# A change to a kernel

A Trainium2 kernel in raw Bass. Each change is traced through the code before it is run; then its result is given, and at the end why.

## The inputs

From the reference program:

~~~python
kernel_name = 'mk_xattn_seq_d4_seqx_r8_68c3e7'
~~~

The reference program's inputs, by name, type and shape:

~~~text
x: float32 [32, 64, 256]
ctx_2048: float32 [32, 64, 256]
mask_1x1xSxS2_fc1: float32 [1, 1, 64, 64]
mask_Bx1xSxS2_ff1: float32 [32, 1, 64, 64]
mask_BxS2_ik0: int32 [32, 64]
L0_xattn_ln1_s: float32 [256]
L0_xattn_ln1_b: float32 [256]
L0_xattn_w_qkv: float32 [256, 768]
L0_xattn_b_qkv: float32 [768]
L0_xattn_w_ao: float32 [256, 256]
L0_xattn_b_ao: float32 [256]
L0_xattn_ln2_s: float32 [256]
L0_xattn_ln2_b: float32 [256]
L0_xattn_w_q: float32 [256, 256]
L0_xattn_b_q: float32 [256]
L0_xattn_w_kv: float32 [256, 512]
L0_xattn_b_kv: float32 [512]
L0_xattn_w_co: float32 [256, 256]
L0_xattn_b_co: float32 [256]
L0_xattn_ln3_s: float32 [256]
L0_xattn_ln3_b: float32 [256]
L0_xattn_w1: float32 [256, 1024]
L0_xattn_b1: float32 [1024]
L0_xattn_w2: float32 [1024, 256]
L0_xattn_b2: float32 [256]
L1_xattn_q_w: float32 [256, 256]
L1_xattn_q_b: float32 [256]
L1_xattn_kv_w: float32 [256, 512]
L1_xattn_kv_b: float32 [512]
L1_xattn_out_w: float32 [256, 256]
L1_xattn_out_b: float32 [256]
L1_xattn_postnorm_w: float32 [256]
L1_xattn_mlp_w1: float32 [256, 1024]
L1_xattn_mlp_b1: float32 [1024]
L1_xattn_mlp_w2: float32 [1024, 256]
L1_xattn_mlp_b2: float32 [256]
L2_xattn_ln1_scale: float32 [256]
L2_xattn_ln1_offset: float32 [256]
L2_xattn_wq1: float32 [256, 2048]
L2_xattn_bq1: float32 [2048]
L2_xattn_wk1: float32 [256, 2048]
L2_xattn_bk1: float32 [2048]
L2_xattn_wv1: float32 [256, 2048]
L2_xattn_bv1: float32 [2048]
L2_xattn_wo1: float32 [2048, 256]
L2_xattn_bo1: float32 [256]
L2_xattn_bias_k1: float32 [1, 1, 16, 128]
L2_xattn_bias_v1: float32 [1, 1, 16, 128]
L2_xattn_ln2_scale: float32 [256]
L2_xattn_ln2_offset: float32 [256]
L2_xattn_wq2: float32 [256, 2048]
L2_xattn_bq2: float32 [2048]
L2_xattn_wk2: float32 [256, 2048]
L2_xattn_bk2: float32 [2048]
L2_xattn_wv2: float32 [256, 2048]
L2_xattn_bv2: float32 [2048]
L2_xattn_wo2: float32 [2048, 256]
L2_xattn_bo2: float32 [256]
L2_xattn_bias_k2: float32 [1, 1, 16, 128]
L2_xattn_bias_v2: float32 [1, 1, 16, 128]
L2_xattn_ln_mlp_scale: float32 [256]
L2_xattn_ln_mlp_offset: float32 [256]
L2_xattn_w_fc1: float32 [256, 1024]
L2_xattn_b_fc1: float32 [1024]
L2_xattn_w_fc2: float32 [1024, 256]
L2_xattn_b_fc2: float32 [256]
L3_xattn_ln1_w: float32 [256]
L3_xattn_ln1_b: float32 [256]
L3_xattn_ln2_w: float32 [256]
L3_xattn_ln2_b: float32 [256]
L3_xattn_maa_x: float32 [256]
L3_xattn_maa_w1: float32 [256, 160]
L3_xattn_maa_w2: float32 [5, 32, 256]
L3_xattn_maa_stack: float32 [5, 256]
L3_xattn_time_decay: float32 [256]
L3_xattn_decay_w1: float32 [256, 64]
L3_xattn_decay_w2: float32 [64, 256]
L3_xattn_faaaa: float32 [32, 8]
L3_xattn_Wr: float32 [256, 256]
L3_xattn_Wk: float32 [256, 256]
L3_xattn_Wv: float32 [256, 256]
L3_xattn_Wg: float32 [256, 256]
L3_xattn_Wo: float32 [256, 256]
L3_xattn_gn_w: float32 [256]
L3_xattn_gn_b: float32 [256]
L3_xattn_ffn_maa_k: float32 [256]
L3_xattn_ffn_maa_r: float32 [256]
L3_xattn_ffn_Wk: float32 [256, 256]
L3_xattn_ffn_Wr: float32 [256, 256]
L3_xattn_ffn_Wv: float32 [256, 256]
~~~

## The kernel

This version passes the check below. Parts that the changes do not touch are left out, as marked.

~~~python
import numpy as np
from contextlib import ExitStack
import concourse.bass as bass
from concourse import mybir
F32 = mybir.dt.float32
I32 = mybir.dt.int32
ALU = mybir.AluOpType
ACT = mybir.ActivationFunctionType
AX = mybir.AxisListType
BATCH, SEQ, DIM = 32, 64, 256
P = 128
PER_TILE = P // SEQ
# ... lines 13 to 17 left out
HEADS, HEAD = 16, 16
# ... lines 19 to 24 left out
        self.sem, self.engine, self.per_round, self.n = sem, engine, per_round, 0
# ... lines 26 to 32 left out
        through = i if self.loop_pass is None else self.loop_pass
# ... lines 34 to 76 left out
WIDE = 128
L2_VECTOR_LINKS = HEADS * 4
L2_WEIGHTS = {}
for _a in (1, 2):
    L2_WEIGHTS |= {f"l2_wo{_a}": (HEADS * WIDE, DIM)}
for _a in (1, 2):
    L2_WEIGHTS |= {f"l2_wv{_a}": (DIM, HEADS * WIDE), f"l2_wq{_a}": (DIM, HEADS * WIDE), f"l2_wk{_a}": (DIM, HEADS * WIDE)}
    COLS[f"l2_bq{_a}"] = (f"L2_xattn_bq{_a}", 0, HEADS * WIDE)
    COLS[f"l2_bk{_a}"] = (f"L2_xattn_bk{_a}", 0, HEADS * WIDE)
    COLS[f"l2_bv{_a}"] = (f"L2_xattn_bv{_a}", 0, HEADS * WIDE)
    COLS[f"l2_bias_k{_a}"] = (f"L2_xattn_bias_k{_a}", 0, HEADS * WIDE)
    COLS[f"l2_bias_v{_a}"] = (f"L2_xattn_bias_v{_a}", 0, HEADS * WIDE)
# ... lines 89 to 211 left out
def decode_and_resample(nc, x_in, ctx, self_mask, cross_mask, key_mask, x_mid, x_out, w0, w1, probs_memory, pT_memory,
                        constants_in, weights_in, start_loads, next_loads, col, row, ident, parity):
    with ExitStack() as held:
        semaphores, running = [], ExitStack()
        def sb(name, shape, dtype=F32):
            return held.enter_context(nc.sbuf_tensor("f_" + name, shape, dtype))
# ... lines 218 to 255 left out
        bank = [held.enter_context(nc.psum_tensor(f"f_bank{b}", [P, BANK], F32)) for b in range(8)]
# ... lines 257 to 261 left out
        mask1_loaded, set_up, ones_ready = sem("mask1_loaded"), sem("set_up"), sem("ones_ready")
# ... lines 263 to 278 left out
        DECODER, LAST = TILES // 2, TILES - 1
# ... lines 280 to 289 left out
        def rows_of(dram, job):
            first = job % DECODER * JOB
            return dram[first:first + JOB, :].rearrange("(u p) d -> p u d", p=P)
# ... lines 293 to 361 left out
        def _(pool):
            nc.gpsimd.memset(minus_half[:], -0.5).then_inc(set_up, 1)
            for s in range(SIDES):
                nc.gpsimd.memset(values_of[s][:], 0.0).then_inc(set_up, 1)
            pool.wait_ge(set_up, 1 + SIDES)
            for s in range(SIDES):
                for e in range(2):
                    nc.gpsimd.memset(vp[s][e * SEQ:(e + 1) * SEQ, :, :, e, HEAD:HEAD + 1], 1.0).then_inc(set_up, 1)
            pool.wait_ge(set_up, 1 + 3 * SIDES)
            for s in range(SIDES):
                nc.gpsimd.memset(key_bias[s][:, :, SEQ:], 0.0).then_inc(set_up, 1)
# ... lines 373 to 406 left out
        def _(act):
# ... lines 408 to 427 left out
            def values(a):
                def step(j):
                    s = j % SIDES
                    if (j, a) == (0, 0):
                        act.wait_ge(set_up, SET_UP)
                    act.wait_ge(filled[3], turn[3][f"vv{a}:{j:x}"])
                    for e in range(2):
                        half = slice(e * SEQ, (e + 1) * SEQ)
                        last = nc.scalar.activation(vp[s][half, :, :, e, 0:HEAD],
                                                    bank[3][half, :].rearrange("k (b h d) -> k b h d", b=4, h=PAIRS), ACT.Copy)
# ... lines 438 to 445 left out
            def probs_transposed(a, u):
                def step(j):
                    q = 2 * u
                    act.wait_ge(filled[4 + q], turn[4 + q][f"tp{a}{q}:{j:x}"])
                    nc.scalar.activation(pT0[ring(f"ss{a}", j)][:, u, 0:PAIRS // 2, :], group[q][:].rearrange("k (j q) -> k j q", q=P),
                                         ACT.Copy).then_inc(evacuated[4 + q], 1)
# ... lines 452 to 471 left out
            def latents_transposed(j):
                s = j % SIDES
                act.wait_ge(filled[0], turn[0][f"Lt:{j:x}"])
                nc.scalar.activation(srcT[s][:, :, :, 1, :].rearrange("f c b t -> f (c b) t"),
                                     bank[0][:].rearrange("f (m t) -> f m t", t=SEQ), ACT.Copy).then_inc(evacuated[0], 1)
# ... lines 477 to 483 left out
            def resampler_values(u):
                def step(j):
                    s = j % SIDES
                    act.wait_ge(filled[3], turn[3][f"Vv{u}:{j:x}"])
                    nc.scalar.activation(v[s][:, 2 * u:2 * u + 2, :, 0:HEAD].rearrange("k b h d -> k (b h) d"),
                                         bank[3][:].rearrange("k (m d) -> k m d", d=HEAD), ACT.Copy).then_inc(evacuated[3], 1)
# ... lines 490 to 496 left out
            def resampler_probs_transposed(u, q):
                def step(j):
                    act.wait_ge(filled[4 + q], turn[4 + q][f"Tp{u}{q}:{j:x}"])
                    nc.scalar.activation(pT1[ring(f"Ss{u}", j)][:, 4 * q:4 * q + 4, :], group[q][:].rearrange("k (j q) -> k j q", q=P),
                                         ACT.Copy).then_inc(evacuated[4 + q], 1)
# ... lines 502 to 530 left out
        def _(dve):
# ... lines 532 to 662 left out
            def mask_bias(j):
                s = j % SIDES
                dve.wait_ge(mask_loaded[s], masks_loaded(j))
                dve.wait_ge(set_up, SET_UP)
# ... lines 667 to 733 left out
            for a in range(2):
                steps |= {f"ke{a}": keys(a), f"sh{a}": lambda j, a=a: add_bias(a, j), f"re{a}": add_residual(a)}
                steps |= {f"mk{a}{g}": mask_scores(a, g) for g in range(4)}
                for u in range(2):
                    steps |= {f"sj{a}{u}": lambda j, a=a, u=u: shift(a, u, j), f"pt{a}{2 * u + 1}": probs_transposed(a, u),
                              f"no{a}{u}": normalise(1 + u, f"at{a}{u}", u)}
# ... lines 740 to 746 left out
        def _(pe):
# ... lines 748 to 750 left out
            def tokens_transposed(source, step):
                takes(0, step)
                for c in range(DC):
                    for u in range(2):
                        last = nc.tensor.transpose(bank[0][:, (2 * c + u) * P:(2 * c + u + 1) * P], source[:, u, c * P:(c + 1) * P], ident)
# ... lines 756 to 762 left out
            def context(name):
                def step(j):
                    pe.wait_ge(c_loaded[j % SIDES], loads(j))
                    if j == 0:
                        pe.wait_ge(*constants_in["ident"])
                    tokens_transposed(c_tile[j % SIDES], f"{name}:{j:x}")
                return step
            def normed(name, norm):
                def step(j):
                    pe.wait_ge(xn_ready, xn_turn[f"{norm}:{j:x}"])
                    if j == 0:
                        pe.wait_ge(*constants_in["ident"])
# ... lines 775 to 811 left out
            def scores(a):
                def step(j):
# ... lines 814 to 818 left out
                    for g in range(4):
                        rows = slice(32 * g, 32 * g + 32)
# ... lines 821 to 828 left out
            def transpose_probs(a, q):
                def step(j):
                    u, half = divmod(q, 2)
# ... lines 832 to 834 left out
                    for i in range(PAIRS // 2):
                        g, c = divmod(half * (PAIRS // 2) + i, DC)
                        last = nc.tensor.transpose(group[q][:, i * P:(i + 1) * P], probs0[r][:, u, g, 2 * c:2 * c + 2, :], ident)
                    last.then_inc(filled[4 + q], 1)
                return step
            def attend(a, u):
                def step(j):
# ... lines 842 to 845 left out
                    takes(1 + u, f"at{a}{u}:{j:x}")
# ... lines 847 to 936 left out
            def resampler_scores(u):
                def step(j):
# ... lines 939 to 944 left out
                    for g in range(4):
                        rows = slice(32 * g, 32 * g + 32)
# ... lines 947 to 954 left out
            def resampler_transpose_probs(u, q):
                def step(j):
                    pe.wait_ge(p_ready, p_turn[f"Ex{u}{q // 2}:{j:x}"])
                    takes(4 + q, f"Tp{u}{q}:{j:x}")
                    for i in range(4):
                        last = nc.tensor.transpose(group[q][:, i * P:(i + 1) * P], probs1[ring(f"Ss{u}", j)][:, q, i, :], ident)
# ... lines 961 to 984 left out
            for a in range(2):
                steps |= {f"kk{a}": project_keys(a), f"qq{a}": project_queries(a), f"vv{a}": project_values(a), f"ss{a}": scores(a),
                          f"ta{a}": transpose_attended(f"ta{a}", f"at{a}0", f"at{a}1"), f"yy{a}": project_out(f"yy{a}", f"ta{a}", wo[a])}
                steps |= {f"tp{a}{q}": transpose_probs(a, q) for q in range(4)}
                steps |= {f"at{a}{u}": attend(a, u) for u in range(2)}
# ... lines 990 to 998 left out
class Normed:
    def __init__(self, nc, sb, sem, x_tile, ps_x, scale_of, bias_of, ident):
        self.nc, self.x_tile, self.ps_x, self.scale_of, self.bias_of, self.ident = nc, x_tile, ps_x, scale_of, bias_of, ident
# ... lines 1002 to 1012 left out
        self.rstd_ready = sem("rstd_ready")
        self.xn_ready = sem("xn_ready")
        self.xT_in_psum = sem("xT_in_psum")
        self.hT_ready = sem("hT_ready")
    def variances(self, dve, r):
        nc = self.nc
        dve.wait_ge(self.x_loaded, count(r, 1, 0) * 16)
        for u in range(2):
            nc.vector.bn_stats(self.stats[u][:], self.x_tile[:, u, :]).then_inc(self.norm_step, 1)
        for u in range(2):
            dve.wait_ge(self.norm_step, count(r, 4, u))
            nc.vector.memset(self.pad[u][:], 0.0)
            nc.vector.bn_aggr(self.mean_var[u][:], self.stats[u][:]).then_inc(self.norm_step, 1)
        for u in range(2):
            dve.wait_ge(self.norm_step, count(r, 4, 2 + u))
            nc.vector.tensor_scalar(self.var_eps[u][:], self.mean_var[u][:, 1:2], LN_EPS, None, ALU.add
                                    ).then_inc(self.var_ready, 1)
    def inverse_deviations(self, pool, r):
        for u in range(2):
            pool.wait_ge(self.var_ready, count(r, 2, u))
            self.nc.gpsimd.tensor_tensor(self.rstd[u][:], self.var_eps[u][:], self.minus_half[:], ALU.pow
                                         ).then_inc(self.rstd_ready, 1)
    def normalised(self, dve, r):
        for u in range(2):
            dve.wait_ge(self.rstd_ready, count(r, 2, u))
            self.nc.vector.tensor_scalar(self.xn[:, u, :], self.x_tile[:, u, :], self.mean_var[u][:, 0:1], self.rstd[u][:],
                                         ALU.subtract, ALU.mult).then_inc(self.xn_ready, 1)
    def transposed(self, pe, r):
        for u in range(2):
            pe.wait_ge(self.xn_ready, count(r, 2, u))
            for c in range(DC):
                last = self.nc.tensor.transpose(self.ps_x[:, (c * 2 + u) * P:(c * 2 + u + 1) * P],
                                                self.xn[:, u, c * P:(c + 1) * P], self.ident)
        last.then_inc(self.xT_in_psum, 1)
    def scaled(self, act, r):
        act.wait_ge(self.xT_in_psum, count(r, 1, 0))
        for c in range(DC):
            last = self.nc.scalar.activation(self.hT[:, c, :], self.ps_x[:, c * 2 * P:(c + 1) * 2 * P], ACT.Identity,
                                             bias=self.bias_of(c), scale=self.scale_of(c))
        last.then_inc(self.hT_ready, 1)
def wide_attention(nc, a, x_in, ctx, x_out, w, wo_in, col, row, ident, prefetch=None):
    with ExitStack() as held:
        semaphores, running = [], ExitStack()
        def sb(name, shape, dtype=F32):
            return held.enter_context(nc.sbuf_tensor(f"l2a{a}_" + name, shape, dtype))
        def sem(name):
            semaphores.append(held.enter_context(nc.semaphore(f"l2a{a}_" + name)))
            return semaphores[-1]
        def bank(name):
            return held.enter_context(nc.psum_tensor(f"l2a{a}_ps_" + name, [P, BANK], F32))
        ROUND = 2 * P
        NU, NB = 2, PER_TILE
        PAIR = HEADS // 2
        KEYS = SEQ + 1
        ONES = 2 * HEADS
        scale = WIDE ** -0.5
        wq, wk, wv, wo = (w[f"l2_{n}{a + 1}"] for n in ("wq", "wk", "wv", "wo"))
        x_tile = sb("x_tile", [P, 2, DIM])
        c_tile = sb("c_tile", [P, 2, DIM])
        one = sb("one", [P, 1])
        cT = sb("cT", [P, DC, ROUND])
        qT = sb("qT", [P, 2, ROUND])
        kT = sb("kT", [P, 2, NB * NU, KEYS])
        v = [[sb(f"v{g}{b}", [P, 4 * WIDE]) for b in range(NB)] for g in range(2)]
        exps = sb("exps", [P, 2 * NU, KEYS])
        probs = sb("probs", [P, 2 * NU, SEQ])
        row_max = sb("row_max", [P, 2 * NU])
        shift = sb("shift", [P, 2 * NU])
        row_sum = sb("row_sum", [P, 2 * NU])
# ... lines 1082 to 1094 stand in the diff
        set_up = sem("set_up")
        gap_ready = sem("gap_ready")
        folded_in_psum = sem("folded_in_psum")
        folded_ready = sem("folded_ready")
        vector_step = sem("vector_step")
        cT_in_psum = sem("cT_in_psum")
        cT_ready = sem("cT_ready")
        q_in_psum, q_ready = sem("q_in_psum"), sem("q_ready")
        k_in_psum, k_ready = sem("k_in_psum"), sem("k_ready")
        learned_key_ready = sem("learned_key_ready")
        v_in_psum, v_ready = sem("v_in_psum"), sem("v_ready")
        s_in_psum = sem("s_in_psum")
        shift_ready = sem("shift_ready")
        exp_ready = sem("exp_ready")
        p_ready = sem("p_ready")
        learned_ready = sem("learned_ready")
        pT_in_psum, pT_ready = sem("pT_in_psum"), sem("pT_ready")
        o_in_psum, o_ready = sem("o_in_psum"), sem("o_ready")
        learnedT_in_psum, learnedT_ready = sem("learnedT_in_psum"), sem("learnedT_ready")
        y_in_psum = sem("y_in_psum")
        y_ready = sem("y_ready")
        sums_read = sem("sums_read")
        res_b_ready = sem("res_b_ready")
        def rows_of(dram, first):
            return dram[bass.ds(first, ROUND), :].rearrange("(u p) d -> p u d", p=P)
        def per_pair(i, p):
            return count(i, PAIR, p)
        def value_event(i, g, b):
            return count(i, 2 * 4, g * 2 + b)
        def slots(engine, slot, end):
            def body(i, more):
                def pair(p):
                    if p < PAIR:
                        return i, p
                    return (i + 1, p - PAIR) if more else None
                for j in range(PAIR):
                    slot(i, j, pair(j + 2), pair(j + 1), (i, j), more)
                end(i, more)
            slot(0, -2, (0, 0), None, None, True)
            slot(0, -1, (0, 1), (0, 0), None, True)
            with engine.Fori(0, ROUNDS - 1) as i:
                body(i, True)
            body(ROUNDS - 1, False)
        def value_block(i, j, more):
            g, b = divmod(j + 3, 2)
            if g < 4:
                return i, g, b
            return (i + 1, g - 4, b) if more else None
        block = running.enter_context(nc.Block())
        @block.sync
        def _(sp):
            sp.dma_start(c_tile[:], rows_of(ctx, 0)).then_inc(c_loaded, 16)
            sp.dma_start(x_tile[:], rows_of(x_in, 0)).then_inc(x_loaded, 16)
            sp.sem_inc(stored, 16)
            if prefetch:
                prefetch(sp)
            with sp.Fori(0, ROUNDS - 1) as i:
                sp.wait_ge(cT_in_psum, count(i, 1, 0))
                sp.nop()
                sp.dma_start(c_tile[:], rows_of(ctx, i * ROUND + ROUND)).then_inc(c_loaded, 16)
                sp.wait_ge(res_b_ready, count(i, 2, 1))
                sp.wait_ge(norm.xn_ready, count(i, 2, 1))
                sp.nop()
                sp.dma_start(x_tile[:], rows_of(x_in, i * ROUND + ROUND)).then_inc(x_loaded, 16)
                sp.wait_ge(y_ready, count(i, 2, 1))
                sp.nop()
                sp.dma_start(rows_of(x_out, i * ROUND), y_out[:]).then_inc(stored, 16)
            sp.wait_ge(y_ready, 2 * ROUNDS)
            sp.dma_start(rows_of(x_out, (ROUNDS - 1) * ROUND), y_out[:]).then_inc(stored, 16)
            sp.wait_ge(stored, 16 * (ROUNDS + 1))
        @block.gpsimd
        def _(pool):
            nc.gpsimd.memset(norm.minus_half[:], -0.5).then_inc(set_up, 1)
            nc.gpsimd.memset(one[:], 1.0).then_inc(set_up, 1)
# ... lines 1169 to 1178 stand in the diff
                nc.gpsimd.tensor_tensor(kT[:, :, :, SEQ], col(f"l2_bias_k{a + 1}", 2 * p, 2).unsqueeze(2).to_broadcast([P, 2, NB * NU]),
                                        one[:].unsqueeze(1).to_broadcast([P, 2, NB * NU]), ALU.mult).then_inc(learned_key_ready, 1)
            def learned_probability(i, p):
                pool.wait_ge(exp_ready, count(i, 4 * PAIR, 4 * p + 3))
                pool.wait_ge(p_ready, per_pair(i, p))
                if p == 0 and (not isinstance(i, int) or i):
                    pool.wait_ge(learnedT_in_psum, count(i - 1, 1, 0))
                nc.gpsimd.tensor_tensor(learned[:, :, 2 * p:2 * p + 2].rearrange("q u h -> q h u"),
                                        exps[:, :, SEQ].rearrange("q (h u) -> q h u", u=NU),
                                        inv_sum[:].rearrange("q (h u) -> q h u", u=NU), ALU.mult).then_inc(learned_ready, 1)
            def residual(i):
                pool.wait_ge(sums_read, count(i, 1, 0))
                pool.wait_ge(x_loaded, count(i, 1, 0) * 16)
                for u in range(2):
                    nc.gpsimd.tensor_tensor(res_b[:, u, :], x_tile[:, u, :], row[f"l2_bo{a + 1}"], ALU.add).then_inc(res_b_ready, 1)
            def slot(i, j, made, attended, projected, more):
                if j == 0:
                    residual(i)
                if made:
                    learned_key(*made)
                    learned_probability(*made)
                if j == 3 and more:
                    norm.inverse_deviations(pool, i + 1)
            slots(pool, slot, lambda i, more: None)
        @block.scalar
        def _(act):
            def queries(i, p):
                act.wait_ge(q_in_psum, per_pair(i, p))
                for n in range(2):
                    last = nc.scalar.activation(qT[:, n, :], ps_q[:, n * ROUND:(n + 1) * ROUND], ACT.Identity,
                                                bias=col(f"l2_bq{a + 1}", 2 * p + n), scale=1.0)
                last.then_inc(q_ready, 1)
            def values(i, g, b):
                act.wait_ge(v_in_psum, value_event(i, g, b))
                nc.scalar.activation(v[g % 2][b][:], ps_v[:], ACT.Copy).then_inc(v_ready, 1)
            def exponentials(i, p):
                act.wait_ge(shift_ready, per_pair(i, p))
                for m in range(2 * NU):
                    nc.scalar.activation(exps[:, m, :], ps_s[:, m * KEYS:(m + 1) * KEYS], ACT.Exp, bias=shift[:, m:m + 1], scale=scale,
# ... lines 1218 to 1230 stand in the diff
                    queries(*made)
                if j == 5 and more:
                    norm.scaled(act, i + 1)
                if made:
                    exponentials(*made)
                if attended:
                    attended_out(*attended)
                if j == PAIR - 2:
                    learned_transposed(i)
                block_of = value_block(i, j, more)
                if block_of:
                    values(*block_of)
            norm.scaled(act, 0)
            values(0, 0, 0)
            slots(act, slot, lambda i, more: None)
        @block.vector
        def _(dve):
            links = Links(vector_step, dve, 2 * PAIR)
            def context(r):
                dve.wait_ge(cT_in_psum, count(r, 1, 0))
                for c in range(DC):
                    last = nc.vector.tensor_copy(cT[:, c, :].rearrange("f (b u t) -> f u b t", b=NB, u=NU),
                                                 ps_v[:, c * ROUND:(c + 1) * ROUND].rearrange("f (u b t) -> f u b t", b=NB, u=NU))
                last.then_inc(cT_ready, 1)
            def keys(i, p):
                dve.wait_ge(k_in_psum, per_pair(i, p))
                for n in range(2):
                    last = nc.vector.tensor_scalar(kT[:, n, :, 0:SEQ], ps_k[:, n * ROUND:(n + 1) * ROUND].rearrange("d (m k) -> d m k", k=SEQ),
                                                   col(f"l2_bk{a + 1}", 2 * p + n), None, ALU.add)
                last.then_inc(k_ready, 1)
            def maxima(i, p):
                dve.wait_ge(s_in_psum, per_pair(i, p))
                before = (i, p - 1) if p else (i - 1, PAIR - 1)
                links.begin(2 * p)
                links.mark(nc.vector.tensor_reduce(row_max[:], ps_s[:, 0:2 * NU * KEYS].rearrange("q (m k) -> q m k", k=KEYS), AX.X, ALU.max))
                links.wait(i)
                if p or not isinstance(i, int) or i:
                    dve.wait_ge(learned_ready, per_pair(*before))
                nc.vector.tensor_scalar(shift[:], row_max[:], -scale, None, ALU.mult).then_inc(shift_ready, 1)
            def normalise(i, p):
                dve.wait_ge(exp_ready, count(i, 4 * PAIR, 4 * p + 3))
                links.begin(2 * p + 1)
                links.mark(nc.vector.reciprocal(inv_sum[:], row_sum[:]))
                links.wait(i)
                nc.vector.tensor_tensor(probs[:], exps[:, :, 0:SEQ], inv_sum[:].unsqueeze(2).to_broadcast([P, 2 * NU, SEQ]), ALU.mult
                                        ).then_inc(p_ready, 1)
            def probs_transposed(i, p):
# ... lines 1278 to 1284 stand in the diff
                dve.wait_ge(res_b_ready, count(i, 2, 1))
                dve.wait_ge(stored, (i + 1) * 16)
                for u in range(2):
                    last = nc.vector.tensor_tensor(y_out[:, u, :], ps_y[:, u * DIM:(u + 1) * DIM], res_b[:, u, :], ALU.add)
                    last.then_inc(y_ready, 1)
                dve.wait_ge(y_ready, count(i, 2, 1))
                dve.sem_inc(sums_read, 1)
            def slot(i, j, made, attended, projected, more):
                if made:
                    keys(*made)
                if j == 5 and more:
                    context(i + 1)
                if attended:
                    probs_transposed(*attended)
                if made:
                    maxima(*made)
                    normalise(*made)
                if j == 2 and more:
                    dve.wait_ge(norm.xT_in_psum, count(i, 1, 0))
                    norm.variances(dve, i + 1)
# ... lines 1305 to 1311 stand in the diff
                    dve.sem_inc(sums_read, 1)
            dve.wait_ge(set_up, 3)
            gap_columns = value_gap[:].rearrange("p h m -> p (h m)")
            bias_v, bv = (col(f"l2_bias_v{a + 1}", 0, HEADS), col(f"l2_bv{a + 1}", 0, HEADS))
            nc.vector.tensor_tensor(gap_columns[:, 0:(HEADS - 1) * (ONES + 2) + 1:ONES + 2], bias_v, bv, ALU.subtract
                                    ).then_inc(gap_ready, 1)
            nc.vector.tensor_copy(gap_columns[:, ONES:HEADS * (ONES + 1):ONES + 1], bv).then_inc(gap_ready, 1)
            norm.variances(dve, 0)
            norm.normalised(dve, 0)
            context(0)
            slots(dve, slot, lambda i, more: add_residual(i))
        @block.tensor
        def _(pe):
            def context(r):
                pe.wait_ge(c_loaded, count(r, 1, 0) * 16)
                for c in range(DC):
                    for u in range(2):
                        last = nc.tensor.transpose(ps_v[:, c * ROUND + u * P:c * ROUND + (u + 1) * P],
                                                   c_tile[:, u, c * P:(c + 1) * P], ident)
                last.then_inc(cT_in_psum, 1)
            def project(ps, weights, p, moving, ready):
                for n in range(2):
                    h = 2 * p + n
                    for k in range(DC):
                        last = nc.tensor.matmul(ps[:, n * ROUND:(n + 1) * ROUND], weights[:, k, h * WIDE:(h + 1) * WIDE], moving[:, k, :],
                                                start=(k == 0), stop=(k == DC - 1))
                last.then_inc(ready, 1)
            def values(i, g, b):
                if (g, b) == (0, 0):
                    pe.wait_ge(cT_ready, count(i, 1, 0))
                else:
                    pe.wait_ge(v_ready, value_event(i, g, b) - 1)
                for k in range(DC):
                    last = nc.tensor.matmul(ps_v[:], cT[:, k, b * P:(b + 1) * P],
                                            wv[:, k, g * 4 * WIDE:(g + 1) * 4 * WIDE],
                                            start=(k == 0), stop=(k == DC - 1))
                last.then_inc(v_in_psum, 1)
            def scores(i, p):
                pe.wait_ge(q_ready, per_pair(i, p))
                pe.wait_ge(k_ready, per_pair(i, p))
                pe.wait_ge(learned_key_ready, per_pair(i, p))
                for n in range(2):
                    for u in range(NU):
                        m = n * NU + u
                        for b in range(NB):
                            last = nc.tensor.matmul(ps_s[b * SEQ:(b + 1) * SEQ, m * KEYS:(m + 1) * KEYS],
                                                    qT[:, n, u * P + b * SEQ:u * P + (b + 1) * SEQ], kT[:, n, b * NU + u, :],
                                                    start=True, stop=True)
                last.then_inc(s_in_psum, 1)
            def transpose_probs(i, p):
                pe.wait_ge(p_ready, per_pair(i, p))
                for n in range(2):
                    last = nc.tensor.transpose(ps_p[:, n * P:(n + 1) * P], probs[:, n * NU:(n + 1) * NU, :].rearrange("q u k -> q (u k)"), ident)
                last.then_inc(pT_in_psum, 1)
            def attend(i, p):
                g, first = divmod(2 * p, 4)
                pe.wait_ge(pT_ready, per_pair(i, p))
                if first == 0:
# ... lines 1370 to 1378 stand in the diff
                    pe.wait_ge(sums_read, count(i, 1, 0))
                pe.wait_ge(o_ready, per_pair(i, p))
                for n in range(2):
                    for u in range(NU):
                        nc.tensor.matmul(ps_y[:, u * DIM:(u + 1) * DIM], oT[:, n, u].rearrange("d b q -> d (b q)"), wo[:, 2 * p + n, :],
                                         start=(p == 0 and n == 0 and u == 0), stop=False, skip_group_check=True)
# ... lines 1385 to 1391 stand in the diff
                for u in range(2):
                    last = nc.tensor.matmul(ps_y[:, u * DIM:(u + 1) * DIM], learnedT[:, u, :], gap_out[:],
                                            start=False, stop=True, skip_group_check=True)
                last.then_inc(y_in_psum, 1)
            def slot(i, j, made, attended, projected, more):
                if made:
                    if made[1] == 0:
                        pe.wait_ge(norm.hT_ready, count(made[0], 1, 0))
                    project(ps_k, wk, made[1], cT, k_in_psum)
                    project(ps_q, wq, made[1], hT, q_in_psum)
                if j == 5 and more:
                    pe.wait_ge(v_ready, value_event(i, 3, 1))
                    context(i + 1)
                    norm.transposed(pe, i + 1)
                if j == PAIR - 1 and attended:
                    pe.wait_ge(learnedT_ready, count(i, 1, 0))
                if attended:
                    transpose_probs(*attended)
                if projected:
                    project_out(*projected)
                if made:
                    scores(*made)
                if attended:
                    attend(*attended)
                if j == PAIR - 2:
                    learned_value(i)
                block_of = value_block(i, j, more)
                if block_of:
                    values(*block_of)
                if j == -1:
                    pe.wait_ge(*wo_in)
                    pe.wait_ge(gap_ready, 2)
                    for h in range(HEADS):
                        last = nc.tensor.matmul(ps_y[0:ONES + 1, 0:DIM], value_gap[:, h, :], wo[:, h, :], start=(h == 0), stop=(h == HEADS - 1))
                    last.then_inc(folded_in_psum, 1)
            context(0)
            norm.transposed(pe, 0)
            values(0, 0, 0)
            slots(pe, slot, lambda i, more: add_learned_value(i))
        running.close()
        cleared(nc, semaphores)
TAIL_FILLS = (("rows", "xm", "x1", "x2", "me", "va"),
              ("d0", "m4", "kp", "gp", "yp", "fk"),
              *((f"u{q}", "mx", "sp0", "sp1") for q in range(4)),
              ("vp", "dc", "rt", "rp", "ru", "fr"),
              ("lo", "os0", "fv"))
TAIL_TENSOR_ORDER = """
xm:0 u0:0 u1:0 d0:0 d1:0 u2:0 u3:0 d2:0 xm:1 d3:0 u0:1 u1:1 d0:1 d1:1 x1:0 u2:1 u3:1 lo:0 d2:1 mx:0 d3:1 xm:2 m4:0
u0:2 kp:0 rp:0 x1:1 u1:2 vp:0 gp:0 dc:0 sp1:0 rt:0 lo:1 d0:2 sp0:0 ru:0 d1:2 u2:2 u3:2 d2:2 mx:1 d3:2 os0:0 os1:0 rp:1
me:0 vp:1 va:0 kp:1 dc:1 x1:2 rt:1 sp1:1 m4:1 lo:2 ru:1 yp:0 sp0:1 gp:1 mx:2 os0:1 os1:1 rp:2 me:1 m4:2 x2:0 kp:2 va:1
vp:2 fk:0 fr:0 xm:3 sp0:2 fv:0 yp:1 u0:3 u1:3 u2:3 u3:3 x2:1 d0:3 d1:3 d2:3 fr:1 d3:3 dc:2 fk:1 sp1:2 rt:2 fv:1 xm:4
ru:2 x1:3 u0:4 u1:4 u2:4 u3:4 d0:4 d1:4 d2:4 lo:3 d3:4 os0:2 os1:2 mx:3 me:2 gp:2 va:2 rp:3 kp:3 vp:3 x1:4 m4:3 dc:3
sp1:3 yp:2 rt:3 lo:4 sp0:3 ru:3 gp:3 x2:2 mx:4 os0:3 os1:3 rp:4 me:3 fk:2 fr:2 va:3 kp:4 vp:4 fv:2 dc:4 sp1:4 rt:4
yp:3 xm:5 ru:4 sp0:4 m4:4 u0:5 u1:5 d0:5 d1:5 u2:5 u3:5 d2:5 d3:5 os0:4 os1:4 gp:4 x2:3 me:4 fk:3 fr:3 va:4 fv:3 xm:6
x1:5 u0:6 u1:6 u2:6 yp:4 lo:5 d0:6 mx:5 d1:6 x2:4 d2:6 u3:6 rp:5 d3:6 fr:4 fk:4 vp:5 fv:4 kp:5 dc:5 sp1:5 xm:7 rt:5
m4:5 x1:6 u0:7 u1:7 d0:7 sp0:5 d1:7 lo:6 u2:7 ru:5 u3:7 d2:7 mx:6 d3:7 os0:5 os1:5 gp:5 me:5 rp:6 x1:7 vp:6 va:5 kp:6
dc:6 sp1:6 rt:6 lo:7 m4:6 ru:6 sp0:6 m4:7 gp:6 mx:7 os0:6 os1:6 rp:7 me:6 yp:5 va:6 kp:7 vp:7 gp:7 x2:5 dc:7 sp1:7
yp:6 rt:7 fk:5 fr:5 sp0:7 fv:5 ru:7 os0:7 os1:7 me:7 x2:6 va:7 fk:6 fr:6 yp:7 fv:6 x2:7 fk:7 fr:7 fv:7
"""
TAIL_VECTOR_ORDER = """
ma:0 ma:1 ma:2 mo:0 la:0 sm:0 p0:0 p2:0 mo:1 p1:0 la:1 rk:0 sm:1 ga:0 a10:0 a11:0 a12:0 a13:0 sc11:0 a00:0 a01:0
sc10:0 a02:0 a03:0 sc00:0 sc01:0 rm00:0 rm01:0 ow:0 rm10:0 p0:1 p2:1 oo:0 p1:1 mo:2 ce:0 la:2 rc:0 nm:0 rk:1 sm:2
a10:1 a11:1 gd:0 a12:1 a13:1 sc11:1 a00:1 r2:0 a01:1 sc10:1 a02:1 a03:1 sc00:1 sc01:1 rm00:1 rm01:1 ow:1 rm10:1 na:0
oo:1 ga:1 p0:2 p2:2 ce:1 ma:3 p1:2 s2:0 rk:2 rc:1 nm:1 gd:1 a00:2 a01:2 a02:2 o1:0 o2:0 r2:1 na:1 a03:2 ma:4 s2:1 mo:3
la:3 a10:2 a11:2 a12:2 a13:2 o1:1 o2:1 sc11:2 sc00:2 sc01:2 sc10:2 sm:3 rm00:2 rm01:2 ow:2 rm10:2 mo:4 la:4 oo:2 p0:3
ce:2 p2:3 p1:3 ga:2 rc:2 nm:2 rk:3 gd:2 sm:4 a10:3 a11:3 r2:2 a12:3 a13:3 na:2 a00:3 sc11:3 a01:3 sc10:3 a02:3 a03:3
sc00:3 sc01:3 rm00:3 rm01:3 ow:3 rm10:3 s2:2 oo:3 ga:3 p0:4 ce:3 p2:4 p1:4 ma:5 rc:3 rk:4 nm:3 o1:2 o2:2 gd:3 a10:4
a11:4 a12:4 a13:4 r2:3 sc11:4 a00:4 a01:4 sc10:4 a02:4 a03:4 sc00:4 sc01:4 rm00:4 rm01:4 ow:4 rm10:4 na:3 mo:5 la:5
oo:4 ma:6 ga:4 s2:3 ce:4 o1:3 rc:4 nm:4 o2:3 sm:5 gd:4 r2:4 na:4 p0:5 ma:7 p2:5 s2:4 p1:5 mo:6 la:6 o1:4 o2:4 rk:5
# ... lines 1461 to 1488 left out
def mlp_and_recurrent(nc, x_in, x_out, w, mlp, state_memory, states_in, first_rows, start_state, select, spread, head_mean,
                      col, row, ident):
    with ExitStack() as held:
        semaphores, running = [], ExitStack()
        def sb(name, shape, dtype=F32):
            return held.enter_context(nc.sbuf_tensor("t_" + name, shape, dtype))
# ... lines 1495 to 1500 left out
        NB = JOB // SEQ
        SETS, FOUR = 2, HEAD8 // 2
# ... lines 1503 to 1514 left out
        xnT = per_side("xnT", [P, DC, NB, 1 + SEQ])
# ... lines 1516 to 1523 left out
        half = DC * FOUR * JOB
        hidT = [t[:, 0:half].rearrange("f (h t) -> f h t", h=HC) for t in state_memory]
        state = [t.rearrange("f (a c d t) -> f a c d t", a=SETS, c=DC, d=FOUR) for t in state_memory]
        x5 = [[t[:, half + n * DC * JOB:half + (n + 1) * DC * JOB] for n in range(4)] + [gate_input[s][:]]
# ... lines 1528 to 1533 left out
        bank = [held.enter_context(nc.psum_tensor(f"t_bank{b}", [P, BANK], F32)) for b in range(8)]
# ... lines 1535 to 1538 left out
        set_up, vector_step, scalar_step, pool_step = sem("set_up"), sem("vector_step"), sem("scalar_step"), sem("pool_step")
# ... lines 1540 to 1579 left out
        def _(pool):
            SET_UP = 5 + SIDES
            nc.gpsimd.memset(minus_half[:], -0.5).then_inc(set_up, 1)
            nc.gpsimd.memset(minus_one[:], -1.0).then_inc(set_up, 1)
            nc.gpsimd.memset(one_column[:], 1.0).then_inc(set_up, 1)
            nc.gpsimd.memset(epsilon[:], LN_EPS).then_inc(set_up, 1)
            nc.gpsimd.memset(pad[:], 0.0).then_inc(set_up, 1)
            for s in range(SIDES):
                nc.gpsimd.memset(wT[s][:], 0.0).then_inc(set_up, 1)
            pool.wait_ge(set_up, SET_UP)
# ... lines 1590 to 1607 left out
            def given_rows(r):
                def step(j):
# ... lines 1610 to 1613 left out
                    nc.gpsimd.tensor_tensor(xnT[s][:, :, :, 0], rowsT[:, :, r, j * NB:(j + 1) * NB],
                                            one_column[:].unsqueeze(1).to_broadcast([P, DC, NB]), ALU.mult).then_inc(rows_ready, 1)
# ... lines 1616 to 1627 left out
            def start(a):
                def step(j):
# ... lines 1630 to 1636 left out
                    for c in range(DC):
                        last = nc.gpsimd.tensor_tensor(state[s][:, a, c, :, 0:JOB:SEQ],
                                                       start_state[:, c, j * NB:(j + 1) * NB, a * FOUR:(a + 1) * FOUR].rearrange("p b d -> p d b"),
                                                       one_column[:].unsqueeze(1).to_broadcast([P, FOUR, NB]), ALU.mult)
# ... lines 1641 to 1653 left out
        def _(act):
            links = Links(scalar_step, act, 0)
            def all_rows():
                act.wait_ge(filled[0], 1)
                nc.scalar.activation(rowsT[:].rearrange("f c r b -> f (c r b)"), bank[0][:, 0:DC * 2 * BATCH], ACT.Copy
# ... lines 1659 to 1712 left out
            def copied(b, name, out):
                def step(j):
                    act.wait_ge(filled[b], turn[b][f"{name}:{j:x}"])
                    nc.scalar.activation(out[j % SIDES][:], bank[b][:], ACT.Copy).then_inc(evacuated[b], 1)
# ... lines 1717 to 1720 left out
            def rates(j):
                s = j % SIDES
                act.wait_ge(filled[6], turn[6][f"rt:{j:x}"])
                if j < SIDES:
                    act.wait_ge(set_up, 5 + SIDES)
# ... lines 1726 to 1739 left out
            def roots(j):
                act.wait_ge(filled[0], turn[0][f"va:{j:x}"])
                if j == 0:
                    act.wait_ge(set_up, 5 + SIDES)
# ... lines 1744 to 1767 left out
        def _(dve):
            links = Links(vector_step, dve, 0)
            def statistics(first):
                def step(j):
                    s = j % SIDES
                    if first is None:
# ... lines 1774 to 1776 left out
                    else:
                        dve.wait_ge(evacuated[1], turn[1][f"{first}:{j:x}"])
                    source = x_tile[s] if first is None else sums[s]
# ... lines 1780 to 1814 left out
            def part(n):
                def step(j):
                    s = j % SIDES
                    dve.wait_ge(filled[2 + n], turn[2 + n][f"mx:{j:x}"])
                    for c in range(DC):
                        at = slice(c * JOB, (c + 1) * JOB)
                        last = nc.vector.scalar_tensor_tensor(out=x5[s][n][:, at], in0=group[n][:, at], scalar=col("l3_maa_stack", n * DC + c),
                                                              in1=sxT[s][:, at], op0=ALU.add, op1=ALU.mult)
# ... lines 1823 to 1917 left out
            dve.wait_ge(set_up, 5 + SIDES)
# ... lines 1919 to 1928 left out
        def _(pe):
# ... lines 1930 to 1932 left out
            def all_rows():
                for c in range(DC):
                    last = nc.tensor.transpose(bank[0][:, c * 2 * BATCH:(c + 1) * 2 * BATCH], first_rows[:, c * P:(c + 1) * P],
                                               ident[0:2 * BATCH, 0:2 * BATCH])
                last.then_inc(filled[0], 1)
            def normed(name, norm):
                def step(j):
# ... lines 1940 to 1942 left out
                    for c in range(DC):
                        for u in range(2):
                            last = nc.tensor.transpose(bank[0][:, (2 * c + u) * P:(2 * c + u + 1) * P], xn[s][:, u, c * P:(c + 1) * P], ident)
# ... lines 1946 to 1994 left out
            def mixes(j):
# ... lines 1996 to 1999 left out
                for c in range(DC):
                    for n in range(4):
                        rows = slice(LORA * n, LORA * (n + 1))
# ... lines 2003 to 2043 left out
            def value_spreads(a):
                def step(j):
# ... lines 2046 to 2049 left out
                    for c in range(DC):
                        for q in range(4):
                            rows = slice(32 * q, 32 * (q + 1))
# ... lines 2053 to 2119 left out
def program(nc, dram, x_out):
    with ExitStack() as held:
        def sb(name, shape):
            return held.enter_context(nc.sbuf_tensor(name, shape, F32))
        cols = sb("cols", [P, NCOLS])
        rows = sb("rows", [P, NROWS * DIM])
        ident = sb("ident", [P, P])
# ... lines 2127 to 2132 left out
        ident_loaded, cols_loaded, first_loaded, rows_loaded, attend_loaded, l0_loaded, l1_loaded, shared_loaded, wo_loaded, l2_loaded, l3_loaded = (
            held.enter_context(nc.semaphore(n + "_loaded"))
            for n in ("ident", "cols", "first", "rows", "attend", "l0", "l1", "shared", "wo", "l2", "l3"))
        def in_shared(names, shapes, at=0):
            w = {}
            for n in names:
                k, m = shapes[n]
                w[n] = shared[:, at:at + k // P * m].rearrange("p (k m) -> p k m", m=m)
                at += k // P * m
# ... lines 2142 to 2153 left out
        wide = HEADS * WIDE // P * DIM
        w0 = in_shared(L0_WEIGHTS, L0_WEIGHTS, at=3 * wide)
        with ExitStack() as layer1:
            w1 = in_own(layer1, L1_WEIGHTS, L1_WEIGHTS)
            attend_weights = ("l0_w_kv", "l0_w_ao", "l0_w_q")
            def start_loads(sp, part):
                if part == 0:
                    sp.dma_start(ident[:], dram["ident"]).then_inc(ident_loaded, 16)
                    for tile, name in ((cols, "cols"), (parity, "parity")):
                        sp.dma_start(tile[:], dram[name]).then_inc(cols_loaded, 16)
                elif part == 1:
                    load(sp, {"l0_w_qkv": w0["l0_w_qkv"]}, first_loaded)
                elif part == 2:
# ... lines 2167 to 2172 left out
            decode_and_resample(nc, dram["x"], dram["ctx"], dram["self_mask"], dram["cross_mask"], dram["key_mask"], between[0], between[1],
                                w0, w1, shared[:, 0:wide], shared[:, wide:2 * wide],
                                {"ident": (ident_loaded, 16), "cols": (cols_loaded, 32), "w_qkv": (first_loaded, 16), "rows": (rows_loaded, 16),
                                 "w_attend": (attend_loaded, 48)},
                                ((l0_loaded, 16 * (len(w0) - 4)), (l1_loaded, 16 * len(w1))), start_loads,
                                lambda sp: load(sp, {n: w_shared[n] for n in ("l2_wq1", "l2_wk1")}, shared_loaded), col, row, ident[:], parity)
        wait_for(shared_loaded, 3)
        with ExitStack() as layer2:
            mlp = in_own(layer2, ("l2_w_fc1", "l2_w_fc2"), L2_WEIGHTS)
            w3 = in_shared(L3_WEIGHTS, L3_WEIGHTS, at=2 * wide)
            at = 2 * wide + sum(k // P * m for k, m in L3_WEIGHTS.values())
            def in_tail(columns):
                nonlocal at
                at += columns
                return shared[:, at - columns:at]
# ... lines 2188 to 2192 left out
            assert at <= 4 * wide
# ... lines 2194 to 2196 left out
            with ExitStack() as attentions:
# ... lines 2198 to 2203 left out
                def prefetch3(sp):
# ... lines 2205 to 2210 left out
                    for c in range(DC):
                        first = 2 * DIM + c * P * HEAD8
                        sp.dma_start(start_state[:, c], ctx_rows[:, first:first + P * HEAD8].rearrange("b (p d) -> p b d", d=HEAD8)
                                     ).then_inc(l3_loaded, 16)
                wide_attention(nc, 0, between[1], dram["ctx"], inside[0], w_shared | w2, (wo_loaded, 16), col, row, ident[:], prefetch2)
                wait_for(l2_loaded, len(w2) + 1)
                wide_attention(nc, 1, inside[0], dram["ctx"], inside[1], w_shared | w2, (l2_loaded, 16 * (len(w2) + 1)), col, row, ident[:],
                               prefetch3)
            wait_for(l3_loaded, loads3)
            mlp_and_recurrent(nc, inside[1], x_out, w3, mlp, state_memory, (l3_loaded, 16 * loads3), first_rows, start_state, select, spread,
                              head_mean, col, row, ident[:])
def laid_out(inputs):
# ... lines 2223 to 2248 left out
    out["cols"] = np.concatenate([a[name].reshape(-1)[first:first + n].reshape(-1, P).T for name, first, n in COLS.values()], 1)
    out["rows"] = np.concatenate([a[name].reshape(-1) for name in ROWS.values()])[None]
    out["ident"] = np.eye(P, dtype=np.float32)
# ... lines 2252 to 2263 left out
~~~

## The check

Each version is built for the chip and then run in the instruction-level simulator with its race detector on. The run must end, and the outputs must be finite and agree with the reference within bounds. A version can fail by a data race, a semaphore race, a deadlock, NaN or inf, wrong values, a read of memory that it has not written, or a refusal by the build. The simulator fills memory that was never written with NaN and refuses most reads of bytes that still belong to an earlier tile. The race detector takes semaphore waits and drains, with what follows from them, as order. Queue order serves between TensorE's matmuls and transposes, except in the row-tile case below; on another engine it does not order a compute instruction's write after an earlier compute instruction's read, whatever the distance. It also counts as data races, when nothing orders them, two engines on one PSUM bank and 32-partition quadrant, reads included; two matmuls from different row tiles of one tiling mode into one bank and quadrant; and two Pool instructions in which different Q7 cores both read or both write the same 16 partitions, the cores being counted from each operand's start partition. A wait on an engine's compute instruction covers its earlier compute instructions. Most reads of SBUF or PSUM bytes last written under another tensor's name are refused, padding included.

## Change 1, to the kernel above

~~~diff
--- before.py
+++ after.py
@@ -1082,13 +1082,14 @@
         inv_sum = sb("inv_sum", [P, 2 * NU])
         learned = sb("learned", [P, NU, P])
         learnedT = sb("learnedT", [P, NU, P])
-        pT = sb("pT", [P, 2 * NB, NU, SEQ])
+        pT = sb("pT", [P, 2 * NB, SEQ])
         oT = sb("oT", [P, 2, NU, NB, SEQ])
         res_b = sb("res_b", [P, 2, DIM])
         y_out = sb("y_out", [P, 2, DIM])
         value_gap = sb("value_gap", [P, HEADS, ONES + 1])
         gap_out = sb("gap_out", [P, DIM])
         ps_q, ps_k, ps_v, ps_s, ps_p, ps_o, ps_y, ps_x = (bank(n) for n in "qkvspoyx")
+        o_half = [ps_o[:, 0:ROUND], ps_p[:, ROUND:2 * ROUND]]
         norm = Normed(nc, sb, sem, x_tile, ps_x, lambda c: col(f"l2_ln{a}_s", c), lambda c: col(f"l2_ln{a}_b", c), ident)
         hT = norm.hT
         x_loaded, c_loaded, stored = norm.x_loaded, sem("c_loaded"), sem("stored")
@@ -1169,10 +1170,9 @@
             nc.gpsimd.memset(value_gap[:], 0.0).then_inc(set_up, 1)
             nc.gpsimd.memset(gap_out[:], 0.0).then_inc(set_up, 1)
             nc.gpsimd.memset(learned[:], 0.0).then_inc(set_up, 1)
-            nc.gpsimd.memset(pT[:], 0.0).then_inc(set_up, 1)
+            pool.wait_ge(set_up, 5)
+            nc.gpsimd.memset(learned[:, :, ONES:ONES + 1], 1.0).then_inc(set_up, 1)
             pool.wait_ge(set_up, 6)
-            nc.gpsimd.memset(learned[:, :, ONES:ONES + 1], 1.0).then_inc(set_up, 1)
-            pool.wait_ge(set_up, 7)
             norm.inverse_deviations(pool, 0)
             def learned_key(i, p):
                 pool.wait_ge(k_in_psum, per_pair(i, p))
@@ -1218,13 +1218,13 @@
                                          accum_out=row_sum[:, m:m + 1]).then_inc(exp_ready, 1)
             def attended_out(i, p):
                 act.wait_ge(o_in_psum, per_pair(i, p))
-                for n in range(2):
-                    last = nc.scalar.activation(oT[:, n], ps_o[:, n * ROUND:(n + 1) * ROUND].rearrange("d (b u q) -> d u b q", b=NB, u=NU),
+                for u in range(NU):
+                    last = nc.scalar.activation(oT[:, :, u].rearrange("d n b q -> d n (b q)"), o_half[u].rearrange("d (n t) -> d n t", n=2),
                                                 ACT.Copy)
                 last.then_inc(o_ready, 1)
             def learned_transposed(i):
                 act.wait_ge(learnedT_in_psum, count(i, 1, 0))
-                nc.scalar.activation(learnedT[:].rearrange("h u q -> h (u q)"), ps_p[:, ROUND:2 * ROUND], ACT.Copy
+                nc.scalar.activation(learnedT[:].rearrange("h u q -> h (u q)"), ps_x[:, 0:ROUND], ACT.Copy
                                      ).then_inc(learnedT_ready, 1)
             def slot(i, j, made, attended, projected, more):
                 if made:
@@ -1278,7 +1278,7 @@
                 dve.wait_ge(pT_in_psum, per_pair(i, p))
                 for u in range(NU):
                     half = slice(u * SEQ, (u + 1) * SEQ)
-                    last = nc.vector.tensor_copy(pT[half, :, u, :], ps_p[half, 0:ROUND].rearrange("k (m q) -> k m q", q=SEQ))
+                    last = nc.vector.tensor_copy(pT[half], ps_p[half, 0:ROUND].rearrange("k (m q) -> k m q", q=SEQ))
                 last.then_inc(pT_ready, 1)
             def add_residual(i):
                 dve.wait_ge(y_in_psum, count(i, 1, 0))
@@ -1305,7 +1305,7 @@
                 if j == 3 and more:
                     norm.normalised(dve, i + 1)
                 if j == -1:
-                    dve.wait_ge(set_up, 7)
+                    dve.wait_ge(set_up, 6)
                     dve.wait_ge(folded_in_psum, 1)
                     nc.vector.tensor_copy(gap_out[0:ONES + 1, :], ps_y[0:ONES + 1, 0:DIM]).then_inc(folded_ready, 1)
                     dve.wait_ge(folded_ready, 1)
@@ -1370,9 +1370,12 @@
                     pe.wait_ge(v_ready, value_event(i, g, 1))
                 for n in range(2):
                     for b in range(NB):
-                        last = nc.tensor.matmul(ps_o[:, n * ROUND + b * P:n * ROUND + (b + 1) * P],
-                                                v[g % 2][b][:, (first + n) * WIDE:(first + n + 1) * WIDE],
-                                                pT[:, n * NB + b].rearrange("k u q -> k (u q)"), start=True, stop=True)
+                        at = n * NB + b
+                        for u in range(NU):
+                            keys_of = slice(u * SEQ, (u + 1) * SEQ)
+                            last = nc.tensor.matmul(o_half[u][:, at * SEQ:(at + 1) * SEQ],
+                                                    v[g % 2][b][keys_of, (first + n) * WIDE:(first + n + 1) * WIDE],
+                                                    pT[keys_of, at], start=True, stop=True)
                 last.then_inc(o_in_psum, 1)
             def project_out(i, p):
                 if p == 0:
@@ -1385,7 +1388,7 @@
             def learned_value(i):
                 pe.wait_ge(learned_ready, per_pair(i, PAIR - 1))
                 for u in range(2):
-                    last = nc.tensor.transpose(ps_p[:, ROUND + u * P:ROUND + (u + 1) * P], learned[:, u, :], ident)
+                    last = nc.tensor.transpose(ps_x[:, u * P:(u + 1) * P], learned[:, u, :], ident)
                 last.then_inc(learnedT_in_psum, 1)
             def add_learned_value(i):
                 pe.wait_ge(learnedT_ready, count(i, 1, 0))
~~~

### Trace

1. Hunks in the diff's order.
 - Allocation: `pT` shrinks from `[P, 2 * NB, NU, SEQ]` to `[P, 2 * NB, SEQ]`. `o_half` names columns 0:256 of bank `ps_o` and columns 256:512 of bank `ps_p`.
 - Pool set-up: the `pT` memset goes, and the `set_up` counts drop to 5 and 6.
 - ACT: `attended_out` reads both `o_half` views into `oT`. `learned_transposed` reads `ps_x[:, 0:ROUND]` instead of the upper half of `ps_p`.
 - DVE: the `probs_transposed` destination is now `pT[half]`. The `set_up` wait at j = -1 becomes 6.
 - PE: `attend` issues 8 matmuls of 64 contraction rows. `learned_value` writes `ps_x`.

2. `set_up` count. Increments: `minus_half`, `one`, `value_gap`, `gap_out`, `learned` make 5. `pool.wait_ge(set_up, 5)` then orders the ones column after the whole `learned` memset, and that column makes 6. DVE waits for 6 before it writes `gap_out`, and its earlier wait for 3 is unchanged. The counts agree.

3. Is all of `pT` written before it is read, now that the memset is gone? The copy runs for u = 0 and 1 over partitions 0:64 and 64:128, each with 4 blocks of 64 columns, so all 256 columns are covered. PE waits `pT_ready` for the pair before `attend`. The zero blocks that the memset served no longer exist, so nothing unwritten is read.

4. Are the shapes and values right? The transposed pair n lands in `ps_p[:, n*128:(n+1)*128]`, with partitions (u k) and columns (b q). Hence block m = n*2+b, which equals `at`. The matmul takes `v[...][keys_of, 128 columns]` and `pT[keys_of, at]`, both starting at partition 0 or both at 64, with 64 rows. The output is `[128, 64]` at `at*64`. ACT reads 256 columns as (n, 128) into `oT[:, n, u, b, q]`, where (b q) is contiguous. Values match the old block-diagonal product.

5. Row tiles. u = 0 uses rows 0:64 and u = 1 uses rows 64:128. They write different banks, `ps_o` and `ps_p`, so the two row tiles do not meet in a bank. The increment sits on the last matmul, and the Trainium skill's TensorE page says matmuls complete in program order. `o_in_psum` therefore covers both.

6. Does `ps_x` in its new use meet the norm? In slot 5 `norm.transposed(pe, i + 1)` writes `ps_x`, and ACT's `norm.scaled` reads it. In slot 6 PE has made = (i+1, 0) and waits `norm.hT_ready`, which follows that read, before `learned_value(i)` writes. PE waits `learnedT_ready` in slot 7, ahead of the next norm's transposes. In the last round there is no scaled call between. This closes.

7. Bank `ps_p` now has a new reader: ACT `attended_out(i, p)` reads its columns 256:512. The next PE writer of that bank is `transpose_probs(i, p+1)`, into columns 0:256 of all 128 partitions. What orders the two? PE's order in a slot is project, `transpose_probs(*attended)`, `project_out(*projected)`, scores, attend, values. The wait on `o_ready` for pair p stands in `project_out`, after the transposes.

8. First trip by hand. In slot -1 made is (0,1) and attended is (0,0).
 - PE: `transpose_probs(0,0)`, scores (0,1), `attend(0,0)` into `ps_o` and upper `ps_p`, values (1,0), the folding matmuls.
 - ACT: queries (0,1), `exponentials(0,1)`, then `attended_out(0,0)`, then values.
 - Slot 0 on PE: project K and Q for (0,2), then `transpose_probs(0,1)` with `pe.wait_ge(p_ready, per_pair(i, p))`.

9. Does `p_ready` for (0,1) imply that `attended_out(0,0)` has ended? DVE's `normalise(0,1)` waits `exp_ready` of (0,1), which ACT raises before it starts `attended_out(0,0)`. `maxima(0,1)` waits `s_in_psum` and `learned_ready` of (0,0), and Pool's side rests on `exp_ready` and `p_ready` for (0,0). No link reaches `o_ready` of (0,0).

10. Do the value waits cover it by accident? In slot -1 `values(1,0)` waits for `value_event - 1`, the block before it, which ACT copies in slot -2. The wait in `attend` for `v_ready` of (0,1) reaches that same slot -2 copy. ACT's copy in slot -1, the first after `attended_out(0,0)`, is not waited for until PE's `values` in slot 0, which comes after the transposes. `q_ready` for (0,1) precedes `attended_out(0,0)` on ACT. The folding wait is on `wo_in` and `gap_ready`, from DMA and DVE. Nothing closes the pair.

11. A middle trip, slot 2: PE runs `transpose_probs(i,3)` while ACT may still be in `attended_out(i,2)` from slot 1. `p_ready` of pair 3 again follows only exponentials issued before that read. Slots 5 and 7 are covered, by `pe.wait_ge(v_ready, value_event(i, 3, 1))` and by the `learnedT_ready` wait; slots 0 to 4 and 6 have no such line. The old guard at slot 7 existed for exactly this bank, when it held the learned transpose.

12. A second pair in the same bank: DVE's `probs_transposed(0,1)` reads `ps_p` lower columns after `pT_in_psum` of (0,1), again with no link to ACT's `attended_out(0,0)`. The Trainium skill's PSUM page counts any two engines on one bank and quadrant, reads against reads included, and disjoint columns do not help.

13. Is the reverse reuse safe? `attend(i,p+1)` overwrites both halves only after `project_out(i,p)` waited `o_ready`, and after `pT_ready`, so DVE's reads are done. `oT` is rewritten after `o_in_psum` of p+1, later than `project_out(p)` on PE. Those close.

14. Weighing: arithmetic, shapes, counts and the `ps_x` move hold. ACT's read of upper `ps_p` is unordered against the following PE transposes and DVE copy in the same bank, on all quadrants, from slot 0 onward. The race detector goes by waits, so the absent link should be reported whatever the timing. The forecast is a data race of the PSUM-bank kind.

Verdict before the run: it fails with a data race (chance of passing: 4 in 100).

### Result

The version failed with a data race.

~~~text
PsumBankConflict: PSUM bank conflict (core 0): PE WRITE(l2a0_ps_p) and the earlier Activation READ(l2a0_ps_p) both use PSUM bank 4, partitions 0-31, and nothing orders them: the earlier instruction is Activation instruction #490 and engine PE is only synchronized with Activation instructions through #488.
Prior Instruction I-8249 : ACT Activation out=[dt.float32@l2a0_oT_set+128:[[512, 128], [256, 2], [1, 128]]] in=[dt.float32@l2a0_ps_p_set+256:[[512, 128], [1, 256]], 0, 1, 0] func=ActivationFunctionType.Copy  update:S[l2a0_o_ready]++1
Current Instruction I-9002 :  PE Matmult wait:S[l2a0_p_ready]>=R[PE_tmp_8999] out=[dt.float32@l2a0_ps_p_set:[[512, 128], [1, 128]]] in=[dt.float32@ident_set:[[128, 128], [1, 128]], dt.float32@l2a0_probs_set:[[256, 128], [1, 128]]] start_tensor_calc=True stop_tensor_calc=True is_transpose=True tile_size=(128, 128) tile_position=(0, 0) 
~~~

## Trying a fix

Steps 7 to 9 found it: Activation #490 is the `ps_p` read of `attended_out`, and PE's `p_ready` wait covers only through #488. Calling `project_out` first supplies its `o_ready` wait before the transposes, and through `pT_in_psum` also orders the DVE copy of step 12.

~~~diff
--- before.py
+++ after.py
@@ -1409,8 +1409,8 @@
                 if j == PAIR - 1 and attended:
                     pe.wait_ge(learnedT_ready, count(i, 1, 0))
+                if projected:
+                    project_out(*projected)
                 if attended:
                     transpose_probs(*attended)
-                if projected:
-                    project_out(*projected)
                 if made:
                     scores(*made)
~~~

Each `transpose_probs` of pair p+1 now follows the `o_ready` wait of pair p, so ACT's read of `ps_p` is over before PE or DVE uses the bank again. The new risk is a deadlock: `o_ready` comes from ACT's previous slot, and `sums_read` from DVE work ahead of its next transposed copy, so neither needs the delayed transposes. No count changes. A hidden row-tile complaint about `attend` is the remaining doubt. Chance of passing: 90 in 100.

The patched version passed the check.

The pass confirms that calling `project_out` first closes the pair without deadlock, and that the `attend` row tiles raise no report; the patched version was not run on a chip. It cures the fault. Beyond what the bank needs, the transposes now also stand behind the `project_out` matmuls, and in slot 0 behind the `sums_read` wait. All of change 1 is kept.

## Why change 1 failed

The check's own rule decides the case: two engines on one PSUM bank and 32-partition quadrant need an order, even at disjoint columns. Before the change, `attended_out` read only `ps_o`; the upper half of `ps_p` was read only by `learned_transposed`, guarded in slot 7 by `learnedT_ready`.

A chip would be harmed where the two accesses overlap in time: the Trainium skill's PSUM page measures `PSUM_COLLISION` and mostly wrong reads for such an overlap.

The trace in hindsight. Steps 7 to 9 decided it: `transpose_probs` stood before the `o_ready` wait, and `p_ready` reaches only the exponentials.

Step 11 holds for the middle trip that it names, but not for the last round: "Slots 5 and 7 are covered" holds for slot 5 only while `more` is true, because its wait sits under `if j == 5 and more:`. In the last round slot 5 was open too.

Step 12's second pair, DVE against ACT, is closed in the patched version: the copy follows `pT_in_psum`, which now follows the `o_ready` wait in `project_out`. The failing run stopped at the PE write, so that pair was not run to a report.

To carry over. When an engine's output is moved into the free half of a PSUM bank, list the next access to that bank by every engine other than the consumer, the producer included, on the same 32-partition quadrants, whatever its columns, and check that a wait on the consumer's read, direct or through other waits, stands before it; a wait placed later in the same slot orders nothing for it.
